# A change to a kernel

A Trainium2 kernel in raw Bass. Each change is traced through the code before it is run; then its result is given, and at the end why.

## The inputs

The reference program's inputs, by name, type and shape:

~~~text
L0_attn_x: float32 [2, 1024, 128]
L0_attn_Wq: float32 [128, 128]
L0_attn_bq: float32 [128]
L0_attn_Wkv: float32 [128, 256]
L0_attn_bkv: float32 [256]
L0_attn_Wo: float32 [128, 128]
L0_attn_bo: float32 [128]
L0_ffn_Wr: float32 [128, 64]
L0_ffn_br: float32 [64]
L0_ffn_Wup: float32 [64, 128, 32]
L0_ffn_bup: float32 [64, 32]
L0_ffn_Wgate: float32 [64, 128, 32]
L0_ffn_bgate: float32 [64, 32]
L0_ffn_Wdown: float32 [64, 32, 128]
L0_ffn_bdown: float32 [64, 128]
L1_attn_ln_w: float32 [128]
L1_attn_ln_b: float32 [128]
L1_attn_W_qkv: float32 [128, 384]
L1_attn_b_qkv: float32 [384]
L1_attn_W_proj: float32 [128, 128]
L1_attn_b_proj: float32 [128]
L1_ffn_q_nw: float32 [255, 128]
L1_ffn_q_nb: float32 [255]
L1_ffn_q_w1: float32 [256, 128, 16]
L1_ffn_q_b1: float32 [256, 16]
L1_ffn_q_w2: float32 [256, 16, 128]
L1_ffn_q_b2: float32 [256, 128]
L1_ffn_k_nw: float32 [255, 128]
L1_ffn_k_nb: float32 [255]
L1_ffn_k_w1: float32 [256, 128, 16]
L1_ffn_k_b1: float32 [256, 16]
L1_ffn_k_w2: float32 [256, 16, 128]
L1_ffn_k_b2: float32 [256, 128]
L1_ffn_v_nw: float32 [255, 128]
L1_ffn_v_nb: float32 [255]
L1_ffn_v_w1: float32 [256, 128, 16]
L1_ffn_v_b1: float32 [256, 16]
L1_ffn_v_w2: float32 [256, 16, 128]
L1_ffn_v_b2: float32 [256, 128]
L1_ffn_f_nw: float32 [255, 128]
L1_ffn_f_nb: float32 [255]
L1_ffn_f_w1: float32 [256, 128, 16]
L1_ffn_f_b1: float32 [256, 16]
L1_ffn_f_w2: float32 [256, 16, 128]
L1_ffn_f_b2: float32 [256, 128]
L2_attn_Wq: float32 [128, 1024]
L2_attn_Wkv: float32 [128, 2048]
L2_attn_Wo: float32 [1024, 128]
L2_attn_bo: float32 [128]
L2_ffn_Wg: float32 [8, 128]
L2_ffn_W1: float32 [8, 341, 128]
L2_ffn_W2: float32 [8, 341, 128]
L2_ffn_W3: float32 [8, 128, 341]
L3_attn_query_proj: float32 [16, 64, 128]
L3_attn_key_proj: float32 [128, 64]
L3_attn_value_proj: float32 [128, 64]
L3_attn_output_proj: float32 [128, 16, 64]
L3_ffn_weights: float32 [128, 128]
L3_ffn_scale: float32 [128]
L3_ffn_bias: float32 [128]
~~~

## The kernel

This version passes the check below. Parts that the changes do not touch are left out, as marked.

~~~python
from contextlib import ExitStack
import numpy as np
import concourse.bass as bass
from concourse import mybir
from concourse.alu_op_type import AluOpType as ALU
ACT = mybir.ActivationFunctionType
F32 = mybir.dt.float32
BF16 = mybir.dt.bfloat16
AX_X = mybir.AxisListType.X
P = 128
B, S, D = 2, 1024, 128
NT = B * S // P
TB = S // P
W = 512
NG = B * S // W
HEADS = 16
# ... lines 17 to 26 left out
    def sb(self, name, shape, dt=F32):
        return self.ctx.enter_context(self.nc.sbuf_tensor(f"{self.name}_{name}", shape, dt))
    def ps(self, name, shape, dt=F32):
        return self.ctx.enter_context(self.nc.psum_tensor(f"{self.name}_{name}", shape, dt))
    def sem(self, name):
        self.sems.append(self.nc.alloc_semaphore(f"{self.name}_{name}"))
        return self.sems[-1]
# ... lines 34 to 37 left out
def layer_norm(nc, name, src, dst, ident, xT=None, affine=None, root_of_deviation=False, eps=1e-5):
    with Scope(nc, name) as m:
# ... lines 40 to 48 left out
        with nc.Block() as block:
            @block.vector
            def _(dve):
# ... lines 52 to 54 left out
                for t in range(NT):
                    last = nc.vector.bn_aggr(moments[:, t, :], stats[:, t, :])
# ... lines 57 to 76 left out
            if xT is not None:
                @block.tensor
                def _(pe):
                    for g in range(NG):
                        pe.wait_ge(tile_normed, 4 * g + 4)
                        for c in range(4):
                            last = nc.tensor.transpose(turned[:, g, c * P:(c + 1) * P], dst[:, 4 * g + c, :], ident[:])
# ... lines 84 to 93 left out
def narrow_attention(nc, name, x, xT, residual, weights, consts, causal):
    DH, HG = 8, 4
# ... lines 96 to 98 left out
    wq, wk, wv, bq, bk, bv, wo, bo = weights
    q_dram = nc.dram_tensor(f"{name}_q_parts", [3, P, B * S], BF16, kind="Internal").ap()
    k_dram = nc.dram_tensor(f"{name}_k_parts", [3, P, B * S], BF16, kind="Internal").ap()
    with Scope(nc, name) as outer:
# ... lines 103 to 180 left out
        NQ = S // W
        steps = [(Q, k) for Q in range(NQ) for k in range(4 * Q + 4 if causal else TB)]
        NS = len(steps)
# ... lines 184 to 189 left out
        with Scope(nc, name + "m") as m:
            qs = [m.sb(f"qs{b}", [STACK, HG, S], BF16) for b in range(B)]
            ks = [m.sb(f"ks{b}", [STACK, HG, S], BF16) for b in range(B)]
            vb = [m.sb(f"vb{b}", [P, TB, HG, 32]) for b in range(B)]
            plain = m.sb("plain", [3, 2, HG * S], BF16)
            mask = m.sb("mask", [P, 3, P], BF16)
            probs = m.sb("probs", [P, 2, HG, W])
# ... lines 197 to 200 left out
            sums = m.sb("sums", [P, W])
            recip = m.sb("recip", [P, W])
            normed = m.sb("normed", [P, W])
            s_ps = m.ps("s_ps", [P, HG, W])
            m_ps = m.ps("m_ps", [P, 2, W])
            o_ps = m.ps("o_ps", [P, W])
            misc = m.ps("misc", [P, W])
# ... lines 208 to 213 left out
            probs_ready = m.sem("probs_ready")
            probs_free = m.sem("probs_free")
# ... lines 216 to 220 left out
            out_free = m.sem("out_free")
# ... lines 222 to 295 left out
            def pe_sums(pe, u, b, n):
                Q, k = steps[n]
                lo = max(0, k - 4 * Q) * P if causal else 0
                last_k = n + 1 == NS or steps[n + 1][0] != Q
                if k == 0:
                    pe.wait_ge(out_free, u * NQ + Q + 1)
                for j in range(HG):
                    pe.wait_ge(probs_ready, (u * NS + n) * HG + j + 1)
                    mm = nc.tensor.matmul(o_ps[32 * j:32 * j + 32, lo:W], vb[b][:, k, j, :], probs[:, n % 2, j, lo:W],
                                          start=(k == 0), stop=last_k)
                mm.then_inc(probs_free, 1)
# ... lines 307 to 310 left out
            def pe_denominators(pe, u, Q, use):
                pe.wait_ge(out_free, u * NQ + Q + 2)
                pe.wait_ge(misc_free, use + 1)
                nc.tensor.matmul(misc[:], spread_den[:], sums[:], start=True, stop=True).then_inc(misc_full, 1)
            def dve_normalize(dve, u, Q, use):
                dve.wait_ge(misc_full, use + 1)
                nc.vector.reciprocal(recip[:], misc[:]).then_inc(misc_free, 1)
                dve.drain()
                nc.vector.tensor_tensor(normed[:], sums[:], recip[:], ALU.mult).then_inc(normed_ready, 1)
            def pe_project(pe, u, g, Q, use):
                pe.wait_ge(normed_ready, u * NQ + Q + 1)
                pe.wait_ge(misc_free, use + 1)
                for c in range(4):
                    mm = nc.tensor.matmul(misc[:, c * P:(c + 1) * P], normed[:, c * P:(c + 1) * P],
                                          wo_sb[:, g, :], start=True, stop=True)
                mm.then_inc(misc_full, 1)
            def dve_add(dve, b, Q, use):
                dve.wait_ge(misc_full, use + 1)
                at = x[:, b * TB + 4 * Q:b * TB + 4 * Q + 4, :].rearrange("p t n -> p (t n)")
                nc.vector.tensor_tensor(at, misc[:], at, ALU.add).then_inc(misc_free, 1)
                dve.drain()
            q_end = [max(n for n in range(NS) if steps[n][0] == Q) for Q in range(NQ)]
            numbered = [list(enumerate(chunks))[i * share:(i + 1) * share] for i in range(n_steps)]
            def misc_use(u, i):
                return u * NMISC + 1 + i
            with nc.Block() as block:
                @block.sync
                def _(sp):
# ... lines 339 to 347 left out
                    def slots(g, last):
                        for b in range(B):
                            u = 2 * g + b
                            if b == 0 or not last:
                                sp.wait_ge(probs_free, u * NS + 2)
# ... lines 353 to 358 left out
                def _(pool):
# ... lines 360 to 371 left out
                    pool.sem_inc(constants_set, 3)
                    def fill(u, b, g):
# ... lines 374 to 378 left out
                        pool.sem_inc(v_in, 1)
                    for b in range(B):
                        fill(b, b, 0)
                    with pool.Fori(1, G) as g:
                        for b in range(B):
                            pool.wait_ge(probs_free, (2 * g + b - 1) * NS + 2)
                            fill(2 * g + b, b, g)
                @block.tensor
                def _(pe):
                    pe.sem_inc(probs_free, 2)
# ... lines 389 to 392 left out
                    def slots(g, last):
                        for b in range(B):
                            u = 2 * g + b
                            has_next = b == 0 or not last
# ... lines 397 to 414 left out
                            at = 2 * NQ - 2 + has_next
# ... lines 416 to 421 left out
                def _(act):
                    def slot(u):
                        for n, (Q, k) in enumerate(steps):
                            lo = max(0, k - 4 * Q) * P if causal else 0
                            act.wait_ge(probs_free, u * NS + n + 1)
                            for j in range(HG):
                                act.wait_ge(scores_ready, (u * NS + n) * HG + j + 1)
                                nc.scalar.activation(probs[:, n % 2, j, lo:W], s_ps[:, j, lo:W], ACT.Exp,
                                                     scale=SCALE).then_inc(probs_ready, 1)
# ... lines 431 to 433 left out
                def _(dve):
                    nc.vector.memset(part_max[:], NEG)
                    dve.sem_inc(max_free, 2)
                    dve.sem_inc(misc_free, 1)
                    dve.sem_inc(out_free, 1)
                    dve.sem_inc(shift_in, 48)
# ... lines 440 to 443 left out
                    def slots(g, last):
                        for b in range(B):
                            u = 2 * g + b
                            has_next = b == 0 or not last
                            for n in range(NS):
                                for Q in range(NQ - 1):
                                    if n == q_end[Q] + 2:
                                        dve_normalize(dve, u, Q, misc_use(u, 2 * Q))
                                    if n == q_end[Q] + 4:
                                        dve_add(dve, b, Q, misc_use(u, 2 * Q + 1))
                                if has_next and first_step <= n < first_step + n_steps:
# ... lines 455 to 457 left out
                                if n in q_end:
                                    if n == NS - 1 and has_next:
                                        dve_split_shift(dve, u + 1, misc_use(u, 2 * NQ - 2))
                                    dve_evacuate(dve, u, steps[n][0])
                            at = 2 * NQ - 2 + has_next
                            dve_normalize(dve, u, NQ - 1, misc_use(u, at))
                            dve_add(dve, b, NQ - 1, misc_use(u, at + 1))
                    with dve.Fori(0, G - 1) as g:
                        slots(g, False)
                    slots(G - 1, True)
def wide_attention(nc, name, x, xT, weights, consts, shared_keys):
# ... lines 469 to 486 stand in the diff
        kf = [m.sb(f"kf{b}", [P, S]) for b in range(B)]
# ... lines 488 to 499 stand in the diff
        o_ps = m.ps("o_ps", [P, W])
        p_ps = m.ps("p_ps", [P, 2, W])
        misc = m.ps("misc", [P, W])
        loaded = m.sem("loaded")
        constants_set = m.sem("constants_set")
        weights_now = m.sem("weights_now")
        proj_full = m.sem("proj_full")
        proj_free = m.sem("proj_free")
        unit_made = m.sem("unit_made")
        shift_ready = m.sem("shift_ready")
        shift_in = m.sem("shift_in")
# ... lines 511 to 532 stand in the diff
            @block.sync
            def _(sp):
                for dst, src in ((wq_all, wq), (wk_all, wk), (wv_all, wv), (wo_all, wo)):
                    sp.dma_start(dst[:], src).then_inc(loaded, 16)
                sp.dma_start(bo_row[:], bo.partition_broadcast(P)).then_inc(loaded, 16)
                with sp.Fori(0, HEADS) as h:
                    for b in range(B):
                        sp.wait_ge(shift_ready, 2 * h + b + 1)
# ... lines 541 to 549 stand in the diff
                    pool.drain()
                    nc.gpsimd.memset(kf[b][DH:DH + 1, :], 1.0)
                    pool.drain()
                pool.sem_inc(constants_set, 1)
# ... lines 554 to 595 stand in the diff
                if what == "q":
                    nc.vector.tensor_tensor(qm[b][DH:P, cols], bank[DH:P, :], qm[b][DH:P, cols],
                                            ALU.subtract).then_inc(proj_free, 1)
# ... lines 599 to 604 stand in the diff
                    qt, c = chunks[i]
                    pe.wait_ge(max_free, u * NCH + i + 1)
                    q = qm[b][:, qt * P:(qt + 1) * P]
                    nc.tensor.matmul(m_ps[:, i % 2, :], q, kh[b][:, c * W:(c + 1) * W], start=True, stop=False)
                    nc.tensor.matmul(m_ps[:, i % 2, :], q, km[b][:, c * W:(c + 1) * W],
                                     start=False, stop=True).then_inc(max_full, 1)
# ... lines 611 to 621 left out
            def pe_turn_max(pe, u, use):
                pe.wait_ge(neg_max_ready, u + 1)
                pe.wait_ge(misc_free, use + 1)
                nc.tensor.transpose(misc[0:TB, 0:P], neg_max[:], consts["ident_sb"][:]).then_inc(misc_full, 1)
            def dve_shift(dve, u, use):
                dve.wait_ge(misc_full, use + 1)
                dve.wait_ge(shift_in, 16 * u + 16)
                nc.vector.tensor_copy(shift[:], misc[0:TB, 0:P])
                dve.drain()
                dve.sem_inc(misc_free, 1)
                dve.sem_inc(shift_ready, 1)
            def pe_scores(pe, u, b, n):
                Q, k = steps[n]
                if n >= 2:
# ... lines 636 to 773 stand in the diff
        w_sb = m.sb("w_sb", [P, D])
        signs = m.sb("signs", [P, D])
        rows = m.sb("rows", [P, 2, D])
        y = m.sb("y", [P, NG, 4, D])
        y_ps = m.ps("y_ps", [P, NG, W])
        loaded = m.sem("loaded")
        signs_ready = m.sem("signs_ready")
        made = m.sem("made")
        with nc.Block() as block:
# ... lines 783 to 788 left out
            def _(pe):
                pe.wait_ge(signs_ready, 1)
                for g in range(NG):
# ... lines 792 to 795 left out
                    mm.then_inc(made, 1)
            @block.vector
            def _(dve):
# ... lines 799 to 802 left out
                for g in range(NG):
                    dve.wait_ge(made, g + 1)
# ... lines 805 to 814 left out
def top2_experts(nc, name, x, xT, wg, w1, w2, w3, lower):
    E, HT, HP = 8, 3, 114
    with Scope(nc, name) as m:
# ... lines 818 to 845 left out
        with nc.Block() as block:
            @block.sync
            def _(sp):
# ... lines 849 to 858 left out
                with sp.Fori(1, E // 2) as pair:
                    for r in range(2):
                        sp.wait_ge(y_full, (2 * pair + r - 1) * NG + 2)
                        load(2 * pair + r, r)
            @block.tensor
            def _(pe):
# ... lines 865 to 869 left out
                def up(e, r, g, i):
                    n = (e * NG + g) * HT + i
                    k = (g * HT + i) % 2
                    for ps, j, full, freed in ((up_ps, 0, up_full, silu_done), (lin_ps, 1, lin_full, hidden_ready)):
                        pe.wait_ge(freed, n + 1)
                        nc.tensor.matmul(ps[0:HP, k, :], w12[:, r, j, i * HP:(i + 1) * HP],
                                         xT[:, g * W:(g + 1) * W], start=True, stop=True).then_inc(full, 1)
# ... lines 877 to 886 left out
                with pe.Fori(0, E // 2) as pair:
                    for r in range(2):
                        e = 2 * pair + r
                        pe.wait_ge(weights_in[r], 48 * (pair + 1))
# ... lines 891 to 897 left out
            def _(act):
                act.wait_ge(shifted, 1)
                nc.scalar.activation(gating[:], gating[:], ACT.Exp).then_inc(exps_ready, 1)
# ... lines 901 to 911 left out
            def _(dve):
                dve.sem_inc(silu_done, 2)
                dve.sem_inc(hidden_ready, 2)
                dve.sem_inc(y_full, 2)
                dve.sem_inc(y_free, 2)
# ... lines 917 to 958 left out
                def add(e, r, g):
                    dve.wait_ge(y_full, e * NG + g + 3)
                    for c in range(4):
                        t = 4 * g + c
                        last = nc.vector.scalar_tensor_tensor(x[:, t, :], y_ps[:, g % 2, c * P:(c + 1) * P],
# ... lines 964 to 977 left out
def routed_experts(nc, name, x, xT, w, consts):
# ... lines 979 to 982 left out
    with Scope(nc, name) as outer:
        fsT = outer.sb("fsT", [E, N])
        with Scope(nc, name + "r") as m:
# ... lines 986 to 988 left out
            ones = m.sb("ones", [P, E])
# ... lines 990 to 994 left out
            sums = m.sb("sums", [P, 16])
# ... lines 996 to 1017 left out
            with nc.Block() as block:
# ... lines 1019 to 1024 left out
                def _(pe):
                    ident = consts["ident_sb"]
                    pe.wait_ge(loaded, 48)
                    for t in range(NT):
                        at = 2 * (t % TB) + t // TB
# ... lines 1030 to 1055 left out
                def _(dve):
# ... lines 1057 to 1076 left out
                    for h in range(2):
                        at = slice(h * W, (h + 1) * W)
# ... lines 1079 to 1281 left out
def leaf_layers(nc, name, y_tok, yT, outs, w, act_fn, consts):
    DEPTH, NL, LW = 8, 256, 16
    TILES, SUB = NL * LW // P, P // LW
    BLOCKS = NT + TILES
    GROUPS = len(outs) * BLOCKS // 4
    ROW = D + SUB
    T = len(outs)
# ... lines 1289 to 1291 left out
    with Scope(nc, name) as outer:
# ... lines 1293 to 1296 left out
        with Scope(nc, name + "t") as m:
            nw = m.sb("nw", [P, T, NL])
            nb = m.sb("nb", [P, T, NL])
            zeros = m.sb("zeros", [P, BLOCKS // 4 * ROW])
            iota = m.sb("iota", [P, BLOCKS])
            before = m.sb("before", [P, 2, P], BF16)
# ... lines 1303 to 1325 left out
            with nc.Block() as block:
# ... lines 1327 to 1338 left out
                def _(pe):
                    pe.wait_ge(loaded, 64)
                    for n in range(T):
# ... lines 1342 to 1352 left out
                        ones = in_tile[:, n, :, :].rearrange("p t e -> p (t e)")
# ... lines 1354 to 1366 left out
                def _(dve):
# ... lines 1368 to 1373 left out
                    for n in range(T):
# ... lines 1375 to 1381 left out
                        for level in range(DEPTH):
                            k = 2 ** level
                            now = in_tile[:, n, :, :] if level == tile_step else ways[:, level % 2, :, 0:k]
                            nxt = in_tile[:, n, :, :] if level == tile_step - 1 else \
                                ways[:, 1 - level % 2, :, 0:2 * k]
                            nxt = nxt.rearrange("p t (j s) -> p t j s", s=2)
# ... lines 1388 to 1390 left out
                            last = nc.vector.tensor_tensor(nxt[:, :, :, 0], now, nxt[:, :, :, 1], ALU.subtract)
# ... lines 1392 to 1447 left out
        with Scope(nc, name + "l") as m:
            R, Q = 2, 4
# ... lines 1450 to 1460 left out
            s_ps = m.ps("s_ps", [4 * SUB, 2 * W], BF16)
            m_ps = m.ps("m_ps", [P, R, W])
            h_ps = m.ps("h_ps", [P, R, W])
            o_ps = m.ps("o_ps", [P, R, W])
# ... lines 1465 to 1481 left out
            with nc.Block() as block:
# ... lines 1483 to 1559 left out
                def _(act):
# ... lines 1561 to 1563 left out
                    def act_hidden(k, q):
# ... lines 1565 to 1567 left out
                        for c in range(4):
                            last = nc.scalar.activation(active[:, r, c * P:(c + 1) * P], h_ps[:, r, c * P:(c + 1) * P],
# ... lines 1570 to 1639 left out
def single_attention(nc, name, xn, yT, q_tok, k_tok, v_tok, consts):
    SCALE = D ** -0.5
    with Scope(nc, name) as m:
# ... lines 1643 to 1645 left out
        probs = m.sb("probs", [P, 2, S])
        probsT = m.sb("probsT", [P, TB, P])
        top = m.sb("top", [P, 2, 4])
        s_ps = m.ps("s_ps", [P, B, S])
        t_ps = m.ps("t_ps", [P, TB * P])
        o_ps = m.ps("o_ps", [P, W])
# ... lines 1652 to 1656 left out
        probs_ready = m.sem("probs_ready")
# ... lines 1658 to 1660 left out
        out_free = m.sem("out_free")
        ident = consts["ident_sb"]
        with nc.Block() as block:
            @block.gpsimd
            def _(pool):
                pool.wait_ge(qk_copied, B)
                with pool.Fori(0, TB) as t:
                    for b in range(B):
                        pool.wait_ge(probs_ready, 2 * t + 1 + b)
                        nc.gpsimd.tensor_copy(q_now[:, b, :], qT[:, bass.ds(b * S + t * P, P)])
                        pool.drain()
                        pool.sem_inc(q_in, 1)
            @block.tensor
            def _(pe):
# ... lines 1675 to 1682 left out
                with pe.Fori(0, TB) as t:
                    for b in range(B):
                        n = 2 * t + b
                        pe.wait_ge(q_in, n + 1)
                        pe.wait_ge(probs_ready, n + 1)
# ... lines 1688 to 1691 left out
                    for b in range(B):
                        n = 2 * t + b
                        pe.wait_ge(probs_ready, n + 3)
# ... lines 1695 to 1700 left out
                        pe.wait_ge(out_free, n + 1)
# ... lines 1702 to 1705 left out
                pe.wait_ge(out_free, 2 * TB + 1)
# ... lines 1707 to 1713 left out
            def _(act):
                for n, turned_to in enumerate((qT, kT)):
                    for b in range(B):
                        act.wait_ge(qk_turned, B * n + b + 1)
                        nc.scalar.copy(turned_to[:, b * S:(b + 1) * S], s_ps[:, b, :]).then_inc(qk_copied, 1)
                with act.Fori(0, TB) as t:
                    for b in range(B):
                        n = 2 * t + b
                        act.wait_ge(top_ready, n + 1)
                        nc.scalar.activation(probs[:, b, :], s_ps[:, b, :], ACT.Exp, bias=top[:, b, 1:2],
                                             scale=SCALE, accum_out=top[:, b, 2:3]).then_inc(probs_ready, 1)
                    for b in range(B):
# ... lines 1726 to 1728 left out
                        nc.scalar.copy(probsT[:].rearrange("p c n -> p (c n)"), t_ps[:]).then_inc(copied, 1)
# ... lines 1730 to 1733 left out
            def _(dve):
                dve.sem_inc(probs_ready, 2)
                dve.sem_inc(copied, 1)
                dve.sem_inc(out_full, 1)
                dve.sem_inc(out_free, 1)
                with dve.Fori(0, TB) as t:
# ... lines 1740 to 1746 left out
                    for b in range(B):
                        n = 2 * t + b
                        dve.wait_ge(probs_ready, n + 3)
# ... lines 1750 to 1753 left out
                        nc.vector.scalar_tensor_tensor(tile, o_ps[:, 0:D], top[:, b, 3:4], tile,
                                                       ALU.mult, ALU.add).then_inc(out_free, 1)
def constants():
# ... lines 1757 to 1769 left out
    return {
        "ident": ident,
        "ident_bf": ident.astype(bf),
        "mask_q": np.where(q > k, NEG, 0.0).astype(bf),
        "mask_k": np.where(k > q, NEG, 0.0).astype(bf),
        "spread_den": spread_den,
        "widen": widen.astype(bf),
        "iota": np.arange(48, dtype=np.float32),
        "before": np.stack([k < q, k < P], axis=1).astype(bf),
        "spread_expert": spread_expert,
        "rank_row": np.concatenate([np.tile(ranks, (64, 1)), np.tile(ranks + B * S // 2, (64, 1))]),
        "lower": np.tril(np.ones((8, 8), np.float32), -1),
    }
def pad_heads(wo):
    out = np.zeros((4, P, D), np.float32)
    for h in range(HEADS):
        out[h // 4, 32 * (h % 4):32 * (h % 4) + 8, :] = wo[8 * h:8 * h + 8, :]
# ... lines 1787 to 1797 stand in the diff
    Scope.SPENT = []
    with Scope(nc, "all") as m:
        x = m.sb("x", [P, NT, D])
        ident = m.sb("ident", [P, P])
        x_in = m.sem("x_in")
        x_out = m.sem("x_out")
# ... lines 1804 to 1810 left out
        xT_h = m.sb("xT", [P, B * S])
# ... lines 1812 to 1856 left out
        if 4 in stages:
            recycle(nc)
            layer_norm(nc, "n4", x, xn, ident, xT_h)
            wide_attention(nc, "a4", x, xT_h, [a[k] for k in ("a4_wq", "a4_wk", "a4_wv", "a4_wo", "a4_bo")],
                           consts, shared_keys=False)
# ... lines 1862 to 1865 left out
        if 6 in stages:
            recycle(nc)
            layer_norm(nc, "n6", x, xn, ident, xT_h)
            wide_attention(nc, "a6", x, xT_h, [a[k] for k in ("a6_wq", "a6_wk", "a6_wv", "a6_wo", "a6_bo")],
                           consts, shared_keys=True)
# ... lines 1871 to 1879 left out
def layout(i):
    c = np.ascontiguousarray
    i = {k: np.asarray(v) for k, v in i.items()}
    a = {"x": i["L0_attn_x"]}
    kv = i["L0_attn_Wkv"]
    a.update(a0_wq=i["L0_attn_Wq"], a0_wk=c(kv[:, :D]), a0_wv=c(kv[:, D:]), a0_bq=i["L0_attn_bq"],
             a0_bk=c(i["L0_attn_bkv"][:D]), a0_bv=c(i["L0_attn_bkv"][D:]), a0_wo=pad_heads(i["L0_attn_Wo"]),
             a0_bo=i["L0_attn_bo"])
    w, wb = i["L1_attn_W_qkv"], i["L1_attn_b_qkv"]
    a.update(a2_ln_w=i["L1_attn_ln_w"], a2_ln_b=i["L1_attn_ln_b"],
             a2_wq=c(w[:, :D]), a2_wk=c(w[:, D:2 * D]), a2_wv=c(w[:, 2 * D:]),
             a2_bq=c(wb[:D]), a2_bk=c(wb[D:2 * D]), a2_bv=c(wb[2 * D:]),
# ... lines 1892 to 1902 stand in the diff
             f1_wdown=c(i["L0_ffn_Wdown"].reshape(16, P, D).transpose(1, 0, 2)), f1_bdown=i["L0_ffn_bdown"],
             f1_bias=c(np.stack([i["L0_ffn_bup"].reshape(16, P).T, i["L0_ffn_bgate"].reshape(16, P).T], axis=1)))
    a.update(f5_wg=c(i["L2_ffn_Wg"].T), f5_w1=hidden_tiles(i["L2_ffn_W1"].transpose(0, 2, 1)),
             f5_w2=hidden_tiles(i["L2_ffn_W2"].transpose(0, 2, 1)),
             f5_w3=c(hidden_tiles(i["L2_ffn_W3"]).transpose(0, 2, 1).reshape(8, 3, 114, D).transpose(0, 2, 1, 3)))
    a.update(f7_w=c(i["L3_ffn_weights"].T), f7_scale=i["L3_ffn_scale"], f7_bias=i["L3_ffn_bias"])
    for trees in ("qkv", "f"):
        def stack(part):
            return np.stack([i[f"L1_ffn_{k}_{part}"] for k in trees])
        n = len(trees)
        w1 = stack("w1").reshape(n * 32, 8, D, 16).transpose(0, 2, 1, 3).reshape(n * 32, D, P)
        a.update({
            f"f3_{trees}_nw": c(np.pad(stack("nw").transpose(0, 2, 1), ((0, 0), (0, 0), (0, 1)))),
            f"f3_{trees}_nb": c(np.pad(stack("nb"), ((0, 0), (0, 1)))),
            f"f3_{trees}_w12": np.concatenate([w1, stack("w2").reshape(n * 32, P, D),
                                               stack("b1").reshape(n * 32, P, 1)], axis=2),
            f"f3_{trees}_b2": c(stack("b2").reshape(n * 256, D)),
# ... lines 1920 to 1933 left out
~~~

## The check

Each version is built for the chip and then run in the instruction-level simulator with its race detector on. The run must end, and the outputs must be finite and agree with the reference within bounds. A version can fail by a data race, a semaphore race, a deadlock, NaN or inf, wrong values, a read of memory that it has not written, or a refusal by the build. The simulator fills memory that was never written with NaN and refuses most reads of bytes that still belong to an earlier tile.

## Change 1, to the kernel above

~~~diff
--- before.py
+++ after.py
@@ -469,18 +469,20 @@
     DH = 64
     SCALE = DH ** -0.5
     wq, wk, wv, wo, bo = weights
-    NH_K = 1 if shared_keys else HEADS
+    NH_K, NH_V = (1, 1) if shared_keys else (HEADS, HEADS // 2)
+    NB = 8
     NQ = S // W
     steps = [(Q, k) for Q in range(NQ) for k in range(TB)]
     NS = len(steps)
     chunks = [(qt, c) for qt in range(TB) for c in range(2)]
     NCH = len(chunks)
-    PROJ_AT, MAX_AT = 0, 6
+    MAX_AT = 6
     with Scope(nc, name) as m:
         wq_all = m.sb("wq_all", [P, HEADS, P])
         wk_all = m.sb("wk_all", [P, NH_K, P])
-        wv_all = m.sb("wv_all", [P, NH_K, DH])
-        wo_all = m.sb("wo_all", [DH + 1, HEADS, D + 1])
+        wv_all = m.sb("wv_all", [P, NH_V, 2 * DH])
+        wo_all = m.sb("wo_all", [P, HEADS, D])
+        ones = m.sb("ones", [P, P])
         w_now = m.sb("w_now", [P, 2, P])
         bo_row = m.sb("bo_row", [P, D])
         qf = [m.sb(f"qf{b}", [P, S]) for b in range(B)]
@@ -488,12 +490,14 @@
         qm = [m.sb(f"qm{b}", [P, S], BF16) for b in range(B)]
         kh = [m.sb(f"kh{b}", [P, S], BF16) for b in range(B)]
         km = [m.sb(f"km{b}", [P, S], BF16) for b in range(B)]
-        vb = [m.sb(f"vb{b}", [P, TB, DH + 1]) for b in range(B)]
-        probs = m.sb("probs", [P, 3, W])
+        vb = [m.sb(f"vb{b}", [P, TB, 2, DH]) for b in range(B)]
+        probs = m.sb("probs", [P, NB, W])
+        added = m.sb("added", [P, 2, W])
+        den = m.sb("den", [P, W])
         part_max = m.sb("part_max", [P, 2, TB])
         neg_max = m.sb("neg_max", [P, TB])
         shift = m.sb("shift", [TB, P])
-        sums = m.sb("sums", [DH + 1, W])
+        sums = m.sb("sums", [P, W])
         recip = m.sb("recip", [P, 2])
         s_ps = m.ps("s_ps", [P, 2, W])
         m_ps = m.ps("m_ps", [P, 2, W])
@@ -511,22 +515,26 @@
         scores_ready = m.sem("scores_ready")
         probs_ready = m.sem("probs_ready")
         probs_free = m.sem("probs_free")
+        probs_added = m.sem("probs_added")
+        den_ready = m.sem("den_ready")
         max_full = m.sem("max_full")
         max_free = m.sem("max_free")
         neg_max_ready = m.sem("neg_max_ready")
         out_free = m.sem("out_free")
         misc_full = m.sem("misc_full")
         misc_free = m.sem("misc_free")
-        def jobs(first):
+        def jobs(first, e):
             made = [("q", c) for c in range(NQ)]
             if first or not shared_keys:
-                made += [("k", c) for c in range(NQ)] + [("v", 0)]
+                made += [("k", c) for c in range(NQ)]
+            if first or (not shared_keys and e == 0):
+                made += [("v", c) for c in range(2)]
             return made
-        NJ = len(jobs(False))
-        FIRST = [len(jobs(True))] * B if shared_keys else [NJ] * B
-        HEAD_JOBS = sum(FIRST)
-        def job_index(h, b, i):
-            return HEAD_JOBS + ((h - 1) * B + b) * NJ + i if not isinstance(h, int) or h else sum(FIRST[:b]) + i
+        def job_index(hp, e, b, i):
+            if shared_keys:
+                u = 4 * hp + 2 * e + b
+                return 6 * u + i if isinstance(hp, int) and u < 2 else 8 + 2 * u + i
+            return 20 * hp + (0, 6, 12, 16)[2 * e + b] + i
         def misc_use(u, i):
             return u * (2 * NQ + 1) + 1 + i
         with nc.Block() as block:
@@ -541,9 +549,9 @@
                         sp.dma_start(qf[b][DH:DH + 1, :], shift[:]).then_inc(shift_in, 16)
             @block.gpsimd
             def _(pool):
+                nc.gpsimd.memset(ones[:], 1.0)
+                pool.drain()
                 for b in range(B):
-                    nc.gpsimd.memset(vb[b][:, :, DH:DH + 1], 1.0)
-                    pool.drain()
                     nc.gpsimd.memset(qf[b][DH:P, :], 0.0)
                     pool.drain()
                     nc.gpsimd.memset(kf[b][DH:P, :], 0.0)
@@ -554,42 +562,48 @@
                 pool.wait_ge(loaded, 80)
                 def fetch(h):
                     for n, w in enumerate((wq_all, wk_all)):
-                        if n == 0 or not shared_keys or isinstance(h, int):
+                        if n == 0 or not shared_keys or (isinstance(h, int) and h == 0):
                             nc.gpsimd.tensor_copy(w_now[:, n, :], w[:, h, :] if isinstance(h, int)
                                                   else w[:, bass.ds(h, 1), :].rearrange("p a n -> p (a n)"))
                     pool.drain()
                     pool.sem_inc(weights_now, 1)
+                def after(hp, e):
+                    pool.wait_ge(proj_full, job_index(hp, e, 0, 0))
+                    fetch(2 * hp + e)
                 fetch(0)
-                with pool.Fori(1, HEADS) as h:
-                    pool.wait_ge(proj_full, job_index(h, 0, 0))
-                    fetch(h)
-            def pe_job(pe, h, b, i, what, c):
-                pe.wait_ge(proj_free, job_index(h, b, i) + 1)
-                bank = p_ps[:, i % 2 if not shared_keys or not isinstance(h, int) else i % 2, :]
+                after(0, 1)
+                with pool.Fori(1, HEADS // 2) as hp:
+                    after(hp, 0)
+                    after(hp, 1)
+            def pe_job(pe, hp, e, b, i, what, c):
+                pe.wait_ge(proj_free, job_index(hp, e, b, i) + 1)
+                bank = p_ps[:, i % 2, :]
                 cols = slice(b * S + c * W, b * S + (c + 1) * W)
                 if what in "qk":
                     nc.tensor.matmul(bank, w_now[:, "qk".index(what), :], xT[:, cols],
                                      start=True, stop=True).then_inc(proj_full, 1)
                 else:
-                    hv = 0 if shared_keys else h
-                    for t in range(TB):
+                    hv = 0 if shared_keys else hp
+                    for j in range(4):
+                        t = b * TB + 4 * c + j
                         rhs = wv_all[:, hv, :] if isinstance(hv, int) else \
                             wv_all[:, bass.ds(hv, 1), :].rearrange("p a n -> p (a n)")
-                        mm = nc.tensor.matmul(bank[:, t * DH:(t + 1) * DH], xT[:, b * S + t * P:b * S + (t + 1) * P],
+                        mm = nc.tensor.matmul(bank[:, j * P:(j + 1) * P], xT[:, t * P:(t + 1) * P],
                                               rhs, start=True, stop=True)
                     mm.then_inc(proj_full, 1)
-            def act_job(act, h, b, i, what, c):
-                act.wait_ge(proj_full, job_index(h, b, i) + 1)
+            def act_job(act, hp, e, b, i, what, c):
+                act.wait_ge(proj_full, job_index(hp, e, b, i) + 1)
                 bank = p_ps[:, i % 2, :]
                 if what == "v":
-                    nc.scalar.copy(vb[b][:, :, 0:DH], bank.rearrange("p (t n) -> p t n", n=DH)).then_inc(unit_made, 1)
+                    nc.scalar.copy(vb[b][:, 4 * c:4 * c + 4, :, :].rearrange("p t e n -> p (t e n)"),
+                                   bank).then_inc(unit_made, 1)
                 else:
                     full = (qf if what == "q" else kf)[b]
                     high = (qm if what == "q" else kh)[b]
                     nc.scalar.copy(full[0:DH, c * W:(c + 1) * W], bank[0:DH, :])
                     nc.scalar.copy(high[:, c * W:(c + 1) * W], bank).then_inc(unit_made, 1)
-            def dve_job(dve, h, b, i, what, c):
-                n = job_index(h, b, i)
+            def dve_job(dve, hp, e, b, i, what, c):
+                n = job_index(hp, e, b, i)
                 dve.wait_ge(unit_made, n + 1)
                 bank = p_ps[:, i % 2, :]
                 cols = slice(c * W, (c + 1) * W)
@@ -599,6 +613,7 @@
                 elif what == "k":
                     nc.vector.tensor_tensor(km[b][:, cols], bank, kh[b][:, cols], ALU.subtract).then_inc(proj_free, 1)
                 else:
+                    dve.drain()
                     dve.sem_inc(proj_free, 1)
             def pe_max(pe, u, b, which):
                 for i in which:
@@ -636,138 +651,154 @@
                     pe.wait_ge(probs_ready, u * NS + n - 1)
                 nc.tensor.matmul(s_ps[:, n % 2, :], kf[b][:, k * P:(k + 1) * P], qf[b][:, Q * W:(Q + 1) * W],
                                  start=True, stop=True).then_inc(scores_ready, 1)
-            def pe_sums(pe, u, b, n):
+            def pe_sums(pe, u, e, b, n):
                 Q, k = steps[n]
                 if k == 0:
                     pe.wait_ge(out_free, u * NQ + Q + 1)
-                pe.wait_ge(probs_ready, u * NS + n + 1)
-                nc.tensor.matmul(o_ps[0:DH + 1, :], vb[b][:, k, :], probs[:, n % 2, :],
-                                 start=(k == 0), stop=(k == TB - 1)).then_inc(probs_free, 1)
+                pe.wait_ge(probs_ready, u * NS + n + 2)
+                for j in range(2):
+                    mm = nc.tensor.matmul(o_ps[j * DH:(j + 1) * DH, :], vb[b][:, k + j, e, :],
+                                          probs[:, (n + j) % NB, :], start=(k == 0), stop=(k == TB - 2))
+                mm.then_inc(probs_free, 1)
+            def dve_denominator(dve, u, n):
+                Q, k = steps[n]
+                if k == 0:
+                    return
+                before = probs[:, (n - 2) % NB:(n - 2) % NB + 2, :] if k == 2 else added[:]
+                dve.drain()
+                dve.wait_ge(probs_ready, u * NS + n + 2)
+                nc.vector.tensor_tensor(added[:], before, probs[:, n % NB:n % NB + 2, :],
+                                        ALU.add).then_inc(probs_added, 2 if k == 2 else 1)
+                if k == TB - 2:
+                    dve.drain()
+                    nc.vector.tensor_tensor(den[:], added[:, 0, :], added[:, 1, :], ALU.add).then_inc(den_ready, 1)
             def dve_evacuate(dve, u, Q):
-                dve.wait_ge(probs_free, u * NS + (Q + 1) * TB + 2)
-                nc.vector.tensor_copy(sums[:], o_ps[0:DH + 1, :]).then_inc(out_free, 1)
+                dve.wait_ge(probs_free, u * (NS // 2) + (Q + 1) * (TB // 2) + NB // 2)
+                nc.vector.tensor_copy(sums[:], o_ps[:]).then_inc(out_free, 1)
             def pe_project(pe, u, h, Q, half, use):
                 pe.wait_ge(out_free, u * NQ + Q + 2)
+                pe.wait_ge(den_ready, u * NQ + Q + 1)
                 pe.wait_ge(misc_free, use + 1)
                 rhs = wo_all[:, h, :] if isinstance(h, int) else \
                     wo_all[:, bass.ds(h, 1), :].rearrange("p a n -> p (a n)")
                 for c in range(2):
-                    at = 2 * half + c
-                    mm = nc.tensor.matmul(misc[:, c * (D + 1):(c + 1) * (D + 1)], sums[:, at * P:(at + 1) * P],
-                                          rhs, start=True, stop=True)
+                    cols = slice((2 * half + c) * P, (2 * half + c + 1) * P)
+                    nc.tensor.matmul(misc[:, 2 * c * P:(2 * c + 1) * P], sums[:, cols], rhs, start=True, stop=True)
+                    mm = nc.tensor.matmul(misc[:, (2 * c + 1) * P:(2 * c + 2) * P], den[:, cols], ones[:],
+                                          start=True, stop=True)
                 mm.then_inc(misc_full, 1)
             def dve_add(dve, b, Q, half, use):
                 dve.wait_ge(misc_full, use + 1)
                 for c in range(2):
-                    nc.vector.reciprocal(recip[:, c:c + 1], misc[:, c * (D + 1) + D:(c + 1) * (D + 1)])
+                    nc.vector.reciprocal(recip[:, c:c + 1], misc[:, (2 * c + 1) * P:(2 * c + 1) * P + 1])
                 dve.drain()
                 for c in range(2):
                     t = b * TB + 4 * Q + 2 * half + c
-                    nc.vector.scalar_tensor_tensor(x[:, t, :], misc[:, c * (D + 1):c * (D + 1) + D],
+                    nc.vector.scalar_tensor_tensor(x[:, t, :], misc[:, 2 * c * P:(2 * c + 1) * P],
                                                    recip[:, c:c + 1], x[:, t, :], ALU.mult, ALU.add)
                 dve.drain()
                 dve.sem_inc(misc_free, 1)
             at_max = {MAX_AT + n: [2 * n, 2 * n + 1] for n in range(NCH // 2)}
+            def all_slots(engine, slot):
+                def pair(hp, first, last):
+                    slot(hp, 0, 0, (hp, 0, 1), shared_keys and first)
+                    slot(hp, 0, 1, (hp, 1, 0), False)
+                    slot(hp, 1, 0, (hp, 1, 1), False)
+                    slot(hp, 1, 1, None if last else (hp + 1, 0, 0), False)
+                pair(0, True, False)
+                with engine.Fori(1, HEADS // 2 - 1) as hp:
+                    pair(hp, False, False)
+                pair(HEADS // 2 - 1, False, True)
             @block.tensor
             def _(pe):
                 pe.wait_ge(loaded, 80)
                 pe.wait_ge(constants_set, 1)
                 pe.wait_ge(weights_now, 1)
-                for i, (what, c) in enumerate(jobs(True)):
-                    pe_job(pe, 0, 0, i, what, c)
-                pe.wait_ge(proj_free, FIRST[0] + 2)
+                for i, (what, c) in enumerate(jobs(True, 0)):
+                    pe_job(pe, 0, 0, 0, i, what, c)
+                pe.wait_ge(proj_free, len(jobs(True, 0)) + 2)
                 pe_max(pe, 0, 0, range(NCH))
                 pe_turn_max(pe, 0, 0)
-                def slot(h, b, u, next_h, has_next, first):
-                    nb = 1 - b
+                def slot(hp, e, b, nxt, first):
+                    u, h, nb = 4 * hp + 2 * e + b, 2 * hp + e, 1 - b
                     pe.wait_ge(shift_in, 16 * u + 32)
                     pe_scores(pe, u, b, 0)
-                    made = jobs(first) if has_next else []
+                    made = jobs(first, nxt[1]) if nxt else []
                     for n in range(NS):
                         if n + 1 < NS:
                             pe_scores(pe, u, b, n + 1)
-                        if has_next and n == 0 and b == 1:
-                            pe.wait_ge(weights_now, next_h + 1)
+                        if nxt and n == 0 and b == 1:
+                            pe.wait_ge(weights_now, h + 2)
                         if n < len(made):
-                            pe_job(pe, next_h, nb, n, *made[n])
+                            pe_job(pe, *nxt, n, *made[n])
                         if n == TB + 2 or n == TB + 4:
                             pe_project(pe, u, h, 0, (n - TB - 2) // 2, misc_use(u, (n - TB - 2) // 2))
-                        if has_next and n in at_max:
+                        if nxt and n in at_max:
                             if n == MAX_AT:
-                                pe.wait_ge(proj_free, job_index(next_h, nb, len(made) - 1) + 3)
+                                pe.wait_ge(proj_free, job_index(*nxt, len(made) - 1) + 3)
                             pe_max(pe, u + 1, nb, at_max[n])
-                        if has_next and n == NS - 1:
+                        if nxt and n == NS - 1:
                             pe_turn_max(pe, u + 1, misc_use(u, 2))
-                        pe_sums(pe, u, b, n)
+                        if n % 2:
+                            pe_sums(pe, u, e, b, n - 1)
                     for half in range(2):
-                        pe_project(pe, u, h, NQ - 1, half, misc_use(u, 2 + has_next + half))
-                slot(0, 0, 0, 0, True, shared_keys)
-                slot(0, 1, 1, 1, True, False)
-                with pe.Fori(1, HEADS - 1) as h:
-                    slot(h, 0, 2 * h, h, True, False)
-                    slot(h, 1, 2 * h + 1, h + 1, True, False)
-                slot(HEADS - 1, 0, 2 * HEADS - 2, HEADS - 1, True, False)
-                slot(HEADS - 1, 1, 2 * HEADS - 1, None, False, False)
+                        pe_project(pe, u, h, NQ - 1, half, misc_use(u, 2 + bool(nxt) + half))
+                all_slots(pe, slot)
             @block.scalar
             def _(act):
                 act.wait_ge(constants_set, 1)
-                for i, (what, c) in enumerate(jobs(True)):
-                    act_job(act, 0, 0, i, what, c)
-                def slot(b, u, next_h, has_next, first):
-                    made = jobs(first) if has_next else []
+                for i, (what, c) in enumerate(jobs(True, 0)):
+                    act_job(act, 0, 0, 0, i, what, c)
+                def slot(hp, e, b, nxt, first):
+                    u = 4 * hp + 2 * e + b
+                    made = jobs(first, nxt[1]) if nxt else []
                     for n in range(NS):
                         act.wait_ge(scores_ready, u * NS + n + 1)
-                        act.wait_ge(probs_free, u * NS + n + 1)
-                        nc.scalar.activation(probs[:, n % 2, :], s_ps[:, n % 2, :], ACT.Exp,
+                        if n % 2 == 0:
+                            act.wait_ge(probs_free, u * (NS // 2) + n // 2 + 1)
+                            act.wait_ge(probs_added, u * (NS // 2) + n // 2 + 1)
+                        nc.scalar.activation(probs[:, n % NB, :], s_ps[:, n % 2, :], ACT.Exp,
                                              scale=SCALE).then_inc(probs_ready, 1)
                         if n < len(made):
-                            act_job(act, next_h, 1 - b, n, *made[n])
-                slot(0, 0, 0, True, shared_keys)
-                slot(1, 1, 1, True, False)
-                with act.Fori(1, HEADS - 1) as h:
-                    slot(0, 2 * h, h, True, False)
-                    slot(1, 2 * h + 1, h + 1, True, False)
-                slot(0, 2 * HEADS - 2, HEADS - 1, True, False)
-                slot(1, 2 * HEADS - 1, None, False, False)
+                            act_job(act, *nxt, n, *made[n])
+                all_slots(act, slot)
             @block.vector
             def _(dve):
                 dve.sem_inc(proj_free, 2)
-                dve.sem_inc(probs_free, 2)
+                dve.sem_inc(probs_free, NB // 2)
+                dve.sem_inc(probs_added, NB // 2)
                 dve.sem_inc(max_free, 2)
                 dve.sem_inc(out_free, 1)
                 dve.sem_inc(misc_free, 1)
                 dve.sem_inc(shift_in, 16)
                 dve.wait_ge(loaded, 80)
                 nc.vector.tensor_tensor(x[:], x[:], bo_row[:, None, :].to_broadcast([P, NT, D]), ALU.add)
-                for i, (what, c) in enumerate(jobs(True)):
-                    dve_job(dve, 0, 0, i, what, c)
+                for i, (what, c) in enumerate(jobs(True, 0)):
+                    dve_job(dve, 0, 0, 0, i, what, c)
                 dve_max(dve, 0, range(NCH))
                 dve_neg_max(dve)
                 dve_shift(dve, 0, 0)
-                def slot(b, u, next_h, has_next, first):
-                    made = jobs(first) if has_next else []
+                def slot(hp, e, b, nxt, first):
+                    u = 4 * hp + 2 * e + b
+                    made = jobs(first, nxt[1]) if nxt else []
                     for n in range(NS):
                         if n < len(made):
-                            dve_job(dve, next_h, 1 - b, n, *made[n])
+                            dve_job(dve, *nxt, n, *made[n])
                         if n == TB + 2 or n == TB + 4:
                             dve_add(dve, b, 0, (n - TB - 2) // 2, misc_use(u, (n - TB - 2) // 2))
-                        if has_next and n in at_max:
+                        if nxt and n in at_max:
                             dve_max(dve, u + 1, at_max[n])
                             if n == max(at_max):
                                 dve_neg_max(dve)
-                        if has_next and n == NS - 1:
+                        if nxt and n == NS - 1:
                             dve_shift(dve, u + 1, misc_use(u, 2))
+                        if n % 2:
+                            dve_denominator(dve, u, n - 1)
                         if n % TB == TB - 1:
                             dve_evacuate(dve, u, n // TB)
                     for half in range(2):
-                        dve_add(dve, b, NQ - 1, half, misc_use(u, 2 + has_next + half))
-                slot(0, 0, 0, True, shared_keys)
-                slot(1, 1, 1, True, False)
-                with dve.Fori(1, HEADS - 1) as h:
-                    slot(0, 2 * h, h, True, False)
-                    slot(1, 2 * h + 1, h + 1, True, False)
-                slot(0, 2 * HEADS - 2, HEADS - 1, True, False)
-                slot(1, 2 * HEADS - 1, None, False, False)
+                        dve_add(dve, b, NQ - 1, half, misc_use(u, 2 + bool(nxt) + half))
+                all_slots(dve, slot)
 def binary_linear(nc, name, x, xT, wT, scale, bias):
     TOP = 100.0
     with Scope(nc, name) as m:
@@ -1787,11 +1818,8 @@
     return out
 def twice(w):
     return np.ascontiguousarray(np.concatenate([w, w], axis=2))
-def with_denominator(wo):
-    out = np.zeros((65, HEADS, D + 1), np.float32)
-    out[:64, :, :D] = wo.transpose(1, 0, 2)
-    out[64, :, D] = 1.0
-    return out
+def stacked(wo):
+    return np.ascontiguousarray(np.concatenate([wo, wo], axis=1).transpose(1, 0, 2))
 def hidden_tiles(w):
     return np.ascontiguousarray(np.pad(w, ((0, 0), (0, 0), (0, 1))))
 def program(nc, a, out, stages=range(8)):
@@ -1892,11 +1920,11 @@
              a2_wo=pad_heads(i["L1_attn_W_proj"]), a2_bo=i["L1_attn_b_proj"])
     wkv = i["L2_attn_Wkv"]
     a.update(a4_wq=twice(i["L2_attn_Wq"].reshape(D, HEADS, 64)), a4_wk=twice(wkv[:, :1024].reshape(D, HEADS, 64)),
-             a4_wv=c(wkv[:, 1024:].reshape(D, HEADS, 64)),
-             a4_wo=with_denominator(i["L2_attn_Wo"].reshape(HEADS, 64, D)), a4_bo=i["L2_attn_bo"])
+             a4_wv=c(wkv[:, 1024:].reshape(D, HEADS // 2, P)),
+             a4_wo=stacked(i["L2_attn_Wo"].reshape(HEADS, 64, D)), a4_bo=i["L2_attn_bo"])
     a.update(a6_wq=twice(i["L3_attn_query_proj"].transpose(2, 0, 1)),
-             a6_wk=twice(i["L3_attn_key_proj"].reshape(D, 1, 64)), a6_wv=c(i["L3_attn_value_proj"].reshape(D, 1, 64)),
-             a6_wo=with_denominator(i["L3_attn_output_proj"].transpose(1, 2, 0)), a6_bo=np.zeros(D, np.float32))
+             a6_wk=twice(i["L3_attn_key_proj"].reshape(D, 1, 64)), a6_wv=twice(i["L3_attn_value_proj"].reshape(D, 1, 64)),
+             a6_wo=stacked(i["L3_attn_output_proj"].transpose(1, 2, 0)), a6_bo=np.zeros(D, np.float32))
     up, gate = i["L0_ffn_Wup"], i["L0_ffn_Wgate"]
     a.update(f1_wr=i["L0_ffn_Wr"], f1_br=i["L0_ffn_br"], f1_wup=c(up.transpose(1, 0, 2).reshape(D, 2048)),
              f1_wgate=c(gate.transpose(1, 0, 2).reshape(D, 2048)),
~~~

### Trace

1. The diff, in order.
 - Constants: `NH_V`, `NB = 8`. `wv_all` becomes [P, NH_V, 128], `wo_all` [P, HEADS, D], and `ones` is new.
 - Buffers: `vb` is [P, TB, 2, DH], `probs` has 8 slots, `added` and `den` are new, `sums` is [P, W].
 - Semaphores: `probs_added` and `den_ready` are new.
 - `jobs(first, e)` makes, unshared, two v jobs per head pair and batch; `job_index(hp, e, b, i)` is rewritten.
 - Pool: sets `ones`; `fetch` is driven by `after(hp, e)`.
 - PE, ACT and DVE job bodies take (hp, e, b); the v job fills one 512-column bank.
 - `pe_sums` works on pairs into `o_ps` rows 0:64 and 64:128. `dve_denominator` is new; project and add use `den` and `ones`.
 - Slots are regrouped by head pair, and the host layouts change.

2. Do the job numbers match the jobs made? Unshared: units (e,b) = (0,0), (0,1), (1,0), (1,1) make 6, 6, 4, 4 jobs, with bases 0, 6, 12, 16 and 20 per pair. Shared: u=0 and u=1 make 6 each, then 2 each. `8 + 2 * u` gives 12 at u=2, 14 at u=3, 16 at u=4, as counted. The prologue is `jobs(True, 0)`. In the shared case `slot(0, 0, 0, (0, 0, 1), True)` again makes 6. Every base is even, so `i % 2` follows the global parity. The wait `job_index + 1` with 2 initial credits asks for job idx-2 to be finished, which used the same bank. Numbers agree through the last pair, hp=7, where base 140 ends at 160.

3. Is `w_now` replaced too early? `after(hp, e)` waits for `proj_full` at the first index of the new head, so every matmul of the old head has completed. PE waits `weights_now` ≥ h + 2 before the first job of head h+1, and fetches total h+2 by then. Shared: only h = 0 copies the k weights, and `after(0, 1)` has h = 1, which leaves them. The v jobs read `wv_all`, guarded by `loaded`.

4. Can the new `vb[b]` overwrite values still in use? `vb[0]` for pair hp+1 is made in slot (hp,1,1), and its last reader is `pe_sums` at n=14 of slot (hp,1,0). PE issues that matmul before the v job, and the Trainium skill's TensorE page states that matmuls complete in program order. ACT copies only after `proj_full` from the later matmul. `vb[1]` is made in slot (hp+1,0,0), after its last reader in (hp,1,1). Before first use, PE waits `proj_free` at last index + 3, hence all jobs, the ACT copies included. The removed ones column has no reader left: the new slices cover exactly TB × 2 × 64, all written by c=0 and c=1.

5. The probs ring. ACT at even n waits both counters at 8u + n/2 + 1, with initial credit 4. For global pair g this means g-3 pairs finished, so pair g-4, the former owner of the slots, is done.
 - Pair 4 (n=8): `probs_added` ≥ 5. DVE at n=3 adds 2 and gives 6, after reading pairs 0 and 1.
 - Pair 6 needs 7, given by DVE n=5; pair 7 needs 8, given by n=7.
 - Next slot, pair 0 needs 9: 4 + 4 + 2 = 10 after n=11.
 - Each unit adds 2+1+1 twice, which is 8. The middle unit u=16 starts at 132 and the last, u=31, ends at 260, as the formulas require.
 The odd n writes the second half of a pair already cleared. `probs_free` is also 8 per unit. Its first wait can only be met by the DVE credit, because PE's first sum depends on ACT.

6. Does `then_inc(probs_added, 2 if k == 2 else 1)` break a rule? The Trainium skill's overview gives compute semaphores an increment of 1. It describes no refusal of 2 on an engine instruction, and the printed code shows only `sem_inc` with larger values. The count is right either way the two units are delivered; a small uncertainty over the build stays.

7. `dve_denominator` values. At n=2, `before` is probs 0:2 and the other operand 2:4; at n=4 and n=6 `added` accumulates 4:6 and 6:8. At n=10 the slices are 0:2 and 2:4 again, for Q=1. `dve.drain()` precedes every read of `added`, and another stands before `den`. Both inputs start at partition 0, so the quadrant hazard does not arise.

8. Are `den` and `sums` overwritten while PE reads them? Q=0 is written at DVE n=7 and read by the projects at n=10 and 12. DVE's adds at 10 and 12 wait `misc_full` for both, and the next write is at n=15. Q=1 is consumed after the loop, and the final adds wait likewise before n=7 of the next unit. `den_ready` reaches u*NQ+Q+1 exactly and `out_free` has one credit more. Closed by those `misc_full` waits.

9. `o_ps`. Outputs at partitions 0 and 64 are [64, 512] from a [128, 64] stationary operand. `start` at k=0 clears bits in the written quadrants only, by the skill's PSUM page, so the second start leaves the first group alone. All 128 rows are written before the evacuation waits for 8u + 4(Q+1) + 4. Rows 0:64 hold even tiles and 64:128 odd tiles; `stacked` repeats Wo over both, so the K=128 product adds them. For Q=1, `pe_sums` waits `out_free` before restarting.

10. Project and add: `misc` columns are 0:128 value, 128:256 denominator, then the same for c=1, filling 512. `den` against `ones` sums over partitions. The reciprocals read columns 128 and 384. Each group is a single matmul, so later starts in the bank lose nothing. Pool writes `ones` and drains before `constants_set`, which PE awaits.

11. Could the engines wait in a circle? PE n=7 issues scores 8, max work, then sums 6; DVE n=7 does max, den, evacuate. PE n=9 with k=0 needs that evacuation, which needs PE n=7 only. PE n=15 needs `neg_max_ready` from DVE n=13, turns the max, then sums 14. DVE n=15 takes the shift first, then the denominator, in the same order. ACT at the next unit's n=0 needs DVE n=11 only. At PE n=6 the last job is ACT and DVE n=5, whose probs pair had credit. Scores 0 and 1 of a new unit reuse banks whose exps were awaited by sums 14. No cycle appears.

12. Layouts and space. `a4_wv` as (128, 8, 128) puts head 2hp in columns 0:64, matching e; `a6_wv` is doubled to (128, 1, 128). Both `wo` arrays are (128, 16, 128). SBUF grows 20,864 bytes, bringing the printed buffers of this scope to about 93 KB per partition, with outer buffers well below the limit. PSUM stays 2+2+1+2+1 = 8 banks.

13. Weighing: no certain fault was met. The riskiest new access is ACT overwriting a probs pair that DVE and PE both read; `act.wait_ge(probs_added, ...)` and the matching `probs_free` wait close it. The increment of 2 and the unprinted semaphore budget are the remaining doubt. The forecast is a pass.

Verdict before the run: it passes the check (chance of passing: 86 in 100).

### Result

The version passed the check.

## Why change 1 passed

A near version failed with a semaphore race:

~~~text
SemaphoreRace: DVE (I-16729) increments semaphore 106:a4_proj_free from 6 to 7 and is not ordered after PE (I-13545)'s wait for it >= 6, which can be met by DVE (I-16727) (incremented it to 6) and also by this update: on hardware the wait may pass after either.
~~~

From that version to this one:

~~~diff
--- before.py
+++ after.py
@@ -614,4 +614,5 @@
                     nc.vector.tensor_tensor(km[b][:, cols], bank, kh[b][:, cols], ALU.subtract).then_inc(proj_free, 1)
                 else:
+                    dve.drain()
                     dve.sem_inc(proj_free, 1)
             def pe_max(pe, u, b, which):
~~~

In `dve_job` the v branch reads nothing from `p_ps`; it only signals. The first six jobs are q, q, k, k, v, v, and `proj_free` starts at 2. The second k subtraction raises it to 6 through `then_inc`, and the first v job's bare `dve.sem_inc(proj_free, 1)` raises it to 7. PE waits for 6 before the second v job, which overwrites the bank that subtraction reads. By the message, I-16729's update to 7 could meet that wait as well as I-16727's to 6. By these counts I-16727 is the subtraction and I-16729 the v signal.

The added `dve.drain()` makes the signal follow the subtraction's completion. The rule comes from the message and from the Trainium skill's PSUM page: the sequencer waits only for dispatch, while a drain waits for an idle engine.

The older kernel had the same bare signal, but v was the last job. `pe.wait_ge(proj_free, FIRST[0] + 2)`, or the last index + 3 inside a slot, made PE await the v signal before its next job. The second v job puts a wait between.

On a chip. No chip run of this version is shown, and a pass in the simulator leaves that open.

The trace in hindsight. The forecast was right, but no step examined the line that decides it. Step 1 leaves the added `dve.drain()` out, and step 2 checks the `proj_free` count without asking whether a bare v signal can overtake the k subtraction. Step 11 is false in "needs DVE n=11 only": ACT there also waits `probs_free` for 8(u+1)+1, which PE's sum at n=9 supplies, and `scores_ready`, whose score PE issues only after `shift_in`, which follows DVE's shift at n=15. Step 6 is false in "only `sem_inc` with larger values": DMAs print `.then_inc(loaded, 16)`. Step 12 guesses that outer buffers, partly unprinted, fit. The pass settles the doubts over the increment of 2 and the semaphore budget for this check.

To carry over. When a change adds a job after one whose completion is signalled by a bare `sem_inc`, check whether the new wait can be met by that signal before the preceding engine instruction finishes, and look for a drain before it.
